# Multi-layer graph neural network forward pass, pipelined across a batch of graphs

A Trainium2 kernel in raw Bass, and a series of changes to it. Each change is traced through the code, then its result is given.

The kernel runs a multi-layer graph network over `GRAPHS` graphs as a software pipeline: turn `g` does the light layers of graph `g + 1`, the heavy message-passing and gate layer of graph `g`, and the last attention layer of graph `g - 1`. `run` emits the same sequence of turns for the tensor, vector, scalar and gpsimd engines, partly as a `Fori` loop, while the sync engine has its own sequence that fetches the next graph and stores the finished one. Inputs alternate between two `x_in` halves, and most other buffers are single and reused for each graph. Within the turns, engines are ordered by counting semaphores whose wait values, the setup waits aside, are computed from the graph number. They cover both data being ready and a buffer being free for its next graph.

## The inputs

The reference program's inputs, by name, type and shape:

~~~text
x: float32 [16, 512, 128]
adj: float32 [16, 512, 512]
nodemask: float32 [16, 512]
L0_gnn_W: float32 [128, 128]
L0_gnn_b: float32 [128]
L1_gnn_W: float32 [128, 128]
L1_gnn_b: float32 [128]
L1_gnn_alpha: float32 [1]
L2_gnn_w_se: float32 [3, 128]
L2_gnn_b_se: float32 [3]
L2_gnn_conv1_w: float32 [128, 128, 1]
L2_gnn_bn1_g: float32 [128]
L2_gnn_bn1_b: float32 [128]
L2_gnn_bn1_m: float32 [128]
L2_gnn_bn1_v: float32 [128]
L2_gnn_conv2_w: float32 [128, 128, 17]
L2_gnn_bn2_g: float32 [128]
L2_gnn_bn2_b: float32 [128]
L2_gnn_bn2_m: float32 [128]
L2_gnn_bn2_v: float32 [128]
L2_gnn_w_msg: float32 [128, 128]
L2_gnn_b_msg: float32 [128]
L2_gnn_w_ih: float32 [384, 256]
L2_gnn_b_ih: float32 [384]
L2_gnn_w_hh: float32 [384, 128]
L2_gnn_b_hh: float32 [384]
L3_gnn_W: float32 [128, 128]
L3_gnn_a: float32 [4, 64]
~~~

## The kernel

This version passes the check below. Parts that the changes do not touch are left out, as marked.

~~~python
from contextlib import ExitStack
import concourse.bass as bass
from concourse import mybir
P = 128
F32 = mybir.dt.float32
F32R = mybir.dt.float32r
BF16 = mybir.dt.bfloat16
ALU = mybir.AluOpType
ACT = mybir.ActivationFunctionType
AX = mybir.AxisListType
RMAX = bass.bass_isa.ReduceOp.max
def build_gnn(nc: bass.Bass, x, adj, nodemask, w0, b0, w1, b1, alpha, w_se, b_se, conv1_w, bn1_g, bn1_b,
              bn1_m, bn1_v, conv2_w, bn2_g, bn2_b, bn2_m, bn2_v, w_msg, b_msg, w_ih, b_ih, w_hh, b_hh,
              w3, a3, out):
    GRAPHS, N, D = x.shape
    T = N // P
    TAPS = conv2_w.shape[2]
    PAD = TAPS // 2
    HEADS = a3.shape[0]
    HD = D // HEADS
    SE = w_se.shape[0]
    C = HD + 1
    assert D == P and N == 4 * P and GRAPHS % 2 == 0 and SE == 3
    LN_EPS = 1e-5
    BN_EPS = 1e-5
    ctx = ExitStack()
    with ctx:
        def sb(name, shape, dt=F32):
            return ctx.enter_context(nc.sbuf_tensor(name, shape, dt))
        def sem(name):
            return ctx.enter_context(nc.semaphore(name))
        psum = ctx.enter_context(nc.psum_tensor("psum", [P, 8, N], F32))
        LIGHT, HEAVY, LAST = 0, 2, 5
        def bank(i):
            return psum[:, i, :]
        def tiles(ap, c=P):
            return ap.rearrange("p (t c) -> p t c", c=c)
        ident = sb("ident", [P, P])
        half_pow = sb("half_pow", [P, 8])
        se_nat = sb("se_nat", [SE, P])
        mask_nat = sb("mask_nat", [GRAPHS * T, P])
        mask_sb = sb("mask_sb", [P, GRAPHS * T])
        wT = sb("wT", [P, 3, P])
        NSPLIT = 10 + TAPS
# ... lines 45 to 120 left out
        WX = D + 2 * HEADS
# ... lines 122 to 134 left out
        S = [sb(f"S{i}", [P, T, N], BF16) for i in range(2)]
# ... lines 136 to 186 left out
        h2_hi_ok = sem("h2_hi_ok")
        h2_lo_ok = sem("h2_lo_ok")
        conv1 = sem("conv1")
        c1_ok = sem("c1_ok")
        c1_hi_ok = sem("c1_hi_ok")
        c1_lo_ok = sem("c1_lo_ok")
        s_lin = sem("s_lin")
        s_sq_ok = sem("s_sq_ok")
        s_all = sem("s_all")
        left_f_ok = sem("left_f_ok")
        right_f_ok = sem("right_f_ok")
        lr_hi_ok = sem("lr_hi_ok")
        lr_ok = sem("lr_ok")
        msg_lin = sem("msg_lin")
        msg_b_ok = sem("msg_b_ok")
        msg_ok = sem("msg_ok")
        dist = sem("dist")
        ker_ok = sem("ker_ok")
        kadj_dve = sem("kadj_dve")
        kadj_pool = sem("kadj_pool")
        adj_on_ok = sem("adj_on_ok")
        nmp = sem("nmp")
        n_hi_ok = sem("n_hi_ok")
        n_lo_ok = sem("n_lo_ok")
        conv2 = sem("conv2")
        u_ok = sem("u_ok")
        c_hi_ok = sem("c_hi_ok")
        c_lo_ok = sem("c_lo_ok")
        gru = sem("gru")
        rz_ok = sem("rz_ok")
        q1_ok = sem("q1_ok")
        q2_ok = sem("q2_ok")
        nn_ok = sem("nn_ok")
        hmn_ok = sem("hmn_ok")
        zd_ok = sem("zd_ok")
        xn_ok = sem("xn_ok")
        x3_ok = sem("x3_ok")
        hx_lin = sem("hx_lin")
        hx_ok = sem("hx_ok")
        hsB_ok = sem("hsB_ok")
        mean_lin = sem("mean_lin")
        meanh_ok = sem("meanh_ok")
        ei_lin = sem("ei_lin")
        eh_hi_ok = sem("eh_hi_ok")
        eh_ok = sem("eh_ok")
        ei_rows = sem("ei_rows")
        nei_ok = sem("nei_ok")
        mxl_ok = sem("mxl_ok")
        cB_ok = sem("cB_ok")
        z_ok = sem("z_ok")
        ex_ok = sem("ex_ok")
        ee_ok = sem("ee_ok")
        gf_dve = sem("gf_dve")
        gf_pool = sem("gf_pool")
        gp0_ok = sem("gp0_ok")
        gr_ok = sem("gr_ok")
        gp1_ok = sem("gp1_ok")
        gp2_ok = sem("gp2_ok")
        all_sum = sem("all_sum")
        bf_ok = sem("bf_ok")
        S_ok = sem("S_ok")
        head_sum = sem("head_sum")
        sf_ok = sem("sf_ok")
        v1_ok = sem("v1_ok")
        v2_ok = sem("v2_ok")
        ue_ok = sem("ue_ok")
        tot_ok = sem("tot_ok")
        flag_ok = sem("flag_ok")
        den_ok = sem("den_ok")
        rec_ok = sem("rec_ok")
        fm_ok = sem("fm_ok")
        xf_ok = sem("xf_ok")
        o1_ok = sem("o1_ok")
        o_ok = sem("o_ok")
        x_v = x.rearrange("g (t p) d -> g p t d", p=P)
        adj_v = adj.rearrange("g (t p) m -> g p t m", p=P)
        out_v = out.rearrange("g (t p) d -> g p t d", p=P)
        def wide(col):
            return col.unsqueeze(2).broadcast_to([P, T, D])
        def run(eng, turn, light):
            light(0, 0, 0)
            turn(0, 0, 0, True, True, False)
            turn(1, 1, 1, True, True, True)
            with eng.Fori(0, GRAPHS // 2 - 2, 1) as k:
                turn(2 * k + 2, 0, k + 1, True, True, True)
                turn(2 * k + 3, 1, k + 2, True, True, True)
            turn(GRAPHS - 2, 0, GRAPHS // 2 - 1, True, True, True)
            turn(GRAPHS - 1, 1, 0, False, True, True)
            turn(GRAPHS, 0, 0, False, False, True)
        block = ctx.enter_context(nc.Block())
        @block.sync
        def _(sp):
            def fetch(q, b):
                sp.dma_start(a_nat[:, :, :], adj_v[q]).then_inc(a_loaded, 16)
                sp.dma_start(x_in[b][:, :, :], x_v[q]).then_inc(x_loaded[b], 16)
            fetch(0, 0)
            def load(dst, src):
                sp.dma_start(dst, src).then_inc(set_loaded, 16)
            load(wnat[:, 0, :], w0)
            load(wnat[:, 1, :], w1)
            load(wnat[:, 2, :], w_msg)
            load(wnat[:, 3, :], conv1_w.rearrange("o i k -> o (i k)"))
            load(wnat[:, 4:10, :], w_ih.rearrange("(r o) (c i) -> o r c i", o=P, c=2))
            load(wnat[:, 10:13, :], w_hh.rearrange("(r o) i -> o r i", o=P))
            load(c2nat, conv2_w.rearrange("o i k -> o (i k)"))
            load(se_nat[:, :], w_se)
            load(mask_nat[:, :], nodemask.rearrange("g (t p) -> (g t) p", p=P))
            load(wx[:, 0:D], w3)
            for i, v in enumerate((bn1_g, bn1_b, bn1_m, bn1_v)):
                load(bn[:, 0, i:i + 1], v.unsqueeze(1))
            for i, v in enumerate((bn2_g, bn2_b, bn2_m, bn2_v)):
                load(bn[:, 1, i:i + 1], v.unsqueeze(1))
            load(b0B[:, :], b0.partition_broadcast(P))
            load(b1B[:, :], b1.partition_broadcast(P))
            load(bmB[:, :], b_msg.partition_broadcast(P))
            load(alphaB[:, :], alpha.partition_broadcast(P))
            load(aB[:, :, :, :], a3.rearrange("h (s d) -> h s d", s=2).partition_broadcast(P))
            sp.wait_ge(set_pool, 1)
            for q in range(3):
                load(bse[32 * q:32 * q + SE, :], b_se.unsqueeze(1))
                row = slice(32 * q, 32 * q + 1)
                load(br_a[row, 0:D], b_ih[2 * D:3 * D].unsqueeze(0))
                load(br_a[row, D:3 * D], b_ih[0:2 * D].unsqueeze(0))
                load(br_b[row, D:4 * D], b_hh.unsqueeze(0))
            def value(v):
                return v if isinstance(v, int) else sp.snap(v)
            def turn(g, b, light, last):
                if light:
                    turned4, read, before = value(4 * (g + 1)), value(g + 1), value(g)
                    sp.wait_ge(set_pool, 1)
                    sp.wait_ge(a_turned, turned4)
                    sp.wait_ge(rowsum_ok, read)
                    sp.wait_ge(x1_ok, before)
                    fetch(g + 1, 1 - b)
                if last:
                    sp.wait_ge(set_pool, 1)
                    sp.wait_ge(o_ok, g)
                    sp.dma_start(out_v[g - 1], o_sb[:, :, :]).then_inc(stored, 16)
            turn(0, 0, True, False)
            turn(1, 1, True, True)
            with sp.Fori(2, GRAPHS - 3, 2) as g:
                turn(g, 0, True, True)
                turn(g + 1, 1, True, True)
            turn(GRAPHS - 2, 0, True, True)
            for g in range(GRAPHS - 1, GRAPHS + 1):
                turn(g, 0, False, True)
            sp.wait_ge(stored, 16 * GRAPHS)
        LOADS = 10 + 8 + 5 + 12
        @block.gpsimd
        def _(pool):
            pool.memset(bse[:, :], 0.0)
            pool.memset(br_a, 0.0)
            pool.memset(br_b, 0.0).then_inc(set_pool, 1)
            pool.memset(ident[:, :], 0.0).then_inc(set_pool, 1)
            pool.wait_ge(set_pool, 2)
            pool.affine_select(out=ident[:, :], in_=ident[:, :], compare_op=ALU.not_equal, fill=1.0, base=0,
                               pattern=[[-1, P]], channel_multiplier=1).then_inc(set_pool, 1)
            pool.memset(half_pow[:, :], -0.5).then_inc(set_pool, 1)
            pool.memset(w_se_pad[:, :], 0.0)
            pool.memset(w_ei[:, :], 0.0)
            pool.memset(ones[:, :], 1.0)
            pool.memset(br[:, :], 0.0)
            pool.memset(ones3[:, :], 0.0)
            pool.memset(neg_sq[:, :], 0.0)
            for t in (c1_hi, c1_lo):
                pool.memset(t[:, 0:PAD].bitcast(F32), 0.0)
                ins = pool.memset(t[:, PAD + N:2 * PAD + N].bitcast(F32), 0.0)
            ins.then_inc(set_pool, 1)
            pool.wait_ge(set_pool, 5)
            for q in range(3):
                pool.memset(ones3[32 * q:32 * q + 1, :], 1.0)
                ins = pool.memset(neg_sq[0:SE, 32 * q + 3:32 * q + 5], -1.0)
            ins.then_inc(set_pool, 1)
            pool.wait_ge(set_dve, 1)
            pool.tensor_tensor(bn_rs[:, :], bn_ve[:, :], half_pow[:, 0:2], ALU.pow).then_inc(set_pool, 1)
            def norm(i, q):
                pool.wait_ge(ln_ve_ok[i], q + 1)
                pool.wait_ge(ln_nm_ok[i], q)
                pool.wait_ge(h_ok[i], q)
                pool.tensor_tensor(ln_rs[i][:, :], ln_ve[i][:, :], half_pow[:, 0:T], ALU.pow).then_inc(ln_rs_ok[i], 1)
            def dis_pow(q):
                pool.wait_ge(degs_ok, 2 * (q + 1))
                pool.wait_ge(dmask_ok, q)
                pool.wait_ge(y1_ok, q)
                pool.tensor_tensor(dis[:, :, :].rearrange("p a t -> p (a t)"),
                                   degs[:, :, :].rearrange("p a t -> p (a t)"), half_pow[:, :], ALU.pow
                                   ).then_inc(dis_ok, 1)
            def scale_g0(q):
                pool.wait_ge(t0_ok, q + 1)
                pool.wait_ge(dis_ok, q + 1)
                pool.wait_ge(agg0, q)
                pool.wait_ge(y0_ok, q)
                pool.tensor_tensor(g0[:, :, :], t0[:, :, :], wide(dis[:, 0, :]), ALU.mult).then_inc(g0_ok, 1)
            def scale_y0(q):
                pool.wait_ge(y0_ok, q + 1)
                pool.wait_ge(dmask_ok, q + 1)
                pool.wait_ge(x1_ok, q)
                pool.tensor_tensor(y0[:, :, :], y0[:, :, :], wide(dmask[:, :]), ALU.mult).then_inc(y0m_ok, 1)
            def residual1(q):
                pool.wait_ge(r0_ok, q + 1)
                pool.wait_ge(x1_ok, q + 1)
                pool.wait_ge(x2_ok, q)
                pool.tensor_tensor(r0[:, :, :], r0[:, :, :], x1[:, :, :], ALU.add).then_inc(r1_ok, 1)
            def kernel_adj(q, b, j):
                pool.wait_ge(ker_ok, 4 * q + j + 1)
                pool.wait_ge(aT_dve, 2 * (q + 1))
                pool.wait_ge(nmp, q)
                pool.tensor_tensor(kadj[:, j, :], ker[:, j % 2, :], aT[b][:, j, :], ALU.mult).then_inc(kadj_pool, 1)
            def residual2(q, b):
                pool.wait_ge(nn_ok, q + 1)
                pool.wait_ge(x2_ok, q + 1)
                pool.wait_ge(x3_ok, q)
                pool.tensor_tensor(xn[:, :, :], nn[:, :, :], x2[b][:, :, :], ALU.add).then_inc(xn_ok, 1)
            def mean_col(q):
                pool.wait_ge(set_pool, 1)
                pool.wait_ge(hT_ok[3], q + 1)
                pool.wait_ge(mean_lin, q)
                pool.tensor_scalar(hsB[:, :], ones[:, :], hsum[:, 0:1], 1.0 / N, ALU.mult, ALU.mult).then_inc(hsB_ok, 1)
            def guard(q):
                pool.wait_ge(set_pool, 1)
                pool.wait_ge(mxl_ok, q + 1)
                pool.wait_ge(ex_ok, q)
                pool.partition_all_reduce(cB[:, :], mxl[:, :], P, RMAX).then_inc(cB_ok, 1)
            def weigh_f(q):
                pool.wait_ge(ee_ok, q + 1)
                pool.wait_ge(gr_ok, q)
                pool.wait_ge(gp0_ok, q)
                pool.tensor_tensor(gf[:, :, :, 1, 0:HD], hx[:, :, 0:D].rearrange("p t (h d) -> p t h d", d=HD),
                                   ee[:, 1, :, :].unsqueeze(3).broadcast_to([P, T, HEADS, HD]), ALU.mult
                                   ).then_inc(gf_pool, 1)
            def third_part(q):
                pool.wait_ge(gp1_ok, q + 1)
                pool.wait_ge(head_sum, 4 * q)
                flat = "p t h s c -> p (t h s c)"
                pool.tensor_tensor(gp[2][:, :, :, :, :].rearrange(flat), gf[:, :, :, :, :].rearrange(flat),
                                   gp[1][:, :, :, :, :].rearrange(flat), ALU.subtract).then_inc(gp2_ok, 1)
            def fallback(q, b):
                pool.wait_ge(flag_ok, q + 1)
                pool.wait_ge(meanh_ok, q + 1)
                pool.wait_ge(xf_ok, q)
                pool.tensor_tensor(fm[:, :, :].rearrange("p t (h d) -> p h t d", d=HD),
                                   flag[:, :, :].unsqueeze(3).broadcast_to([P, HEADS, T, HD]),
                                   meanh[:, :].rearrange("p (h d) -> p h d", d=HD).unsqueeze(2).broadcast_to([P, HEADS, T, HD]),
                                   ALU.mult).then_inc(fm_ok, 1)
                pool.wait_ge(fm_ok, q + 1)
                pool.wait_ge(o_ok, q)
                pool.tensor_tensor(fm[:, :, :], fm[:, :, :], x3[b][:, :, :], ALU.add).then_inc(xf_ok, 1)
            def weigh_e(q):
                pool.wait_ge(sf_ok, 4 * (q + 1))
                pool.wait_ge(ee_ok, q + 1)
                pool.wait_ge(o_ok, q)
                pool.tensor_tensor(ue[:, :, :, :], sf[:, :, :, 0, :],
                                   ee[:, 2, :, :].rearrange("p t h -> p h t").unsqueeze(3).broadcast_to([P, HEADS, T, C]),
                                   ALU.mult).then_inc(ue_ok, 1)
            def light_a(q):
                dis_pow(q)
                norm(0, q)
            def light_only(q, b, k):
                light_a(q)
                scale_g0(q)
                scale_y0(q)
                norm(1, q)
                residual1(q)
            def turn(g, b, k, light, heavy, last):
                if heavy:
                    norm(2, g)
                if light:
                    light_a(g + 1)
                if last:
                    norm(3, g - 1)
                    mean_col(g - 1)
                    guard(g - 1)
                if heavy:
                    kernel_adj(g, b, 1)
                if last:
                    weigh_f(g - 1)
                if light:
                    scale_g0(g + 1)
                if heavy:
                    kernel_adj(g, b, 3)
                if last:
                    third_part(g - 1)
                if light:
                    scale_y0(g + 1)
                    norm(1, g + 1)
                    residual1(g + 1)
                if last:
                    weigh_e(g - 1)
                    fallback(g - 1, 1 - b)
                if heavy:
                    residual2(g, b)
            run(pool, turn, light_only)
        @block.scalar
        def _(act):
            def norm(i, q, src):
                act.wait_ge(ln_nm_ok[i], q + 1)
                act.wait_ge(ln_rs_ok[i], q + 1)
                act.wait_ge(turned[i], q)
                if i == 2:
                    act.wait_ge(hmn_ok, q)
                for t in range(T):
                    ins = act.activation(h[i][:, t, :], src[:, t, :], ACT.Relu, bias=ln_nm[i][:, t:t + 1],
                                         scale=ln_rs[i][:, t:t + 1])
                ins.then_inc(h_ok[i], 1)
            def take_aT(q, b, j, warm=True):
                act.wait_ge(a_turned, 4 * q + j + 1)
                if warm:
                    act.wait_ge(adj_on_ok, q - 1)
                    act.wait_ge(kadj_dve, 2 * (q - 1))
                    act.wait_ge(kadj_pool, 2 * (q - 1))
                act.activation(aT[b][:, j, :], bank(LIGHT + j % 2), ACT.Copy).then_inc(aT_act, 1)
            def take_hT(i, q, at, used):
                act.wait_ge(turned[i], q + 1)
                act.wait_ge(used, q)
                if i == 2:
                    act.wait_ge(u_ok, q)
                    act.wait_ge(h2_lo_ok, q)
                    act.wait_ge(s_lin, q)
                if i == 3:
                    act.wait_ge(hsB_ok, q)
                    act.activation(hT[i][:, :], bank(at), ACT.Copy, accum_out=hsum[:, 0:1]).then_inc(hT_ok[i], 1)
                else:
                    act.activation(hT[i][:, :], bank(at), ACT.Copy).then_inc(hT_ok[i], 1)
            def take_c1(q):
                act.wait_ge(conv1, q + 1)
                act.wait_ge(c_lo_ok, q)
                act.activation(c1[:, :], bank(HEAVY + 1), ACT.Relu, bias=bn_sh[:, 0:1]).then_inc(c1_ok, 1)
            def square_s(q):
                act.wait_ge(s_lin, q + 1)
                act.wait_ge(lr_ok, 2 * q)
                act.activation(s_sq[:, :], bank(HEAVY + 2), ACT.Square, bias=bse[:, 0:1]).then_inc(s_sq_ok, 1)
            def sides(q):
                act.wait_ge(s_all, q + 1)
                act.wait_ge(lr_ok, 2 * q)
                act.activation(left_f[:, :], bank(HEAVY + 2), ACT.Identity, bias=left_sc[:, 1:2],
                               scale=left_sc[:, 0:1]).then_inc(left_f_ok, 1)
                act.activation(right_f[:, :], bank(HEAVY + 2), ACT.Identity, bias=right_sc[:, 1:2],
                               scale=right_sc[:, 0:1]).then_inc(right_f_ok, 1)
            def relu_msg(q):
                act.wait_ge(msg_b_ok, q + 1)
                act.wait_ge(nmp, q)
                act.activation(msg[:, :, :], msg_b, ACT.Relu).then_inc(msg_ok, 1)
            def exps(q, js):
                for j in js:
                    act.wait_ge(dist, 4 * q + j + 1)
                    act.wait_ge(kadj_pool if j % 2 else kadj_dve, 2 * q + j // 2)
                    act.activation(ker[:, j % 2, :], bank(HEAVY + 2 * (1 - j % 2)), ACT.Exp).then_inc(ker_ok, 1)
            def take_n(q):
                act.wait_ge(nmp, q + 1)
                act.wait_ge(gru, 4 * q)
                act.activation(n_hi[:, :], bank(HEAVY + 2), ACT.Copy).then_inc(n_hi_ok, 1)
            def relu_conv(q):
                act.wait_ge(u_ok, q + 1)
                act.wait_ge(gru, 4 * q)
                act.activation(c_hi[:, :], u[:, :], ACT.Relu).then_inc(c_hi_ok, 1)
            def gates(q, t):
                act.wait_ge(gru, 4 * q + t + 1)
                act.wait_ge(zd_ok, q)
                act.activation(rz[:, t, :], bank(HEAVY + t % 3)[:, D:3 * D], ACT.Tanh, scale=0.5).then_inc(rz_ok, 1)
            def new_gate(q):
                act.wait_ge(q2_ok, 4 * (q + 1))
                act.wait_ge(xn_ok, q)
                act.activation(nn[:, :, :], q2[:, :, :], ACT.Tanh).then_inc(nn_ok, 1)
            def take_hx(q):
                for i in range(2):
                    act.wait_ge(hx_lin, 2 * q + i + 1)
                    act.wait_ge(S_ok, 4 * q)
                    act.wait_ge(gf_dve, q)
                    act.wait_ge(gf_pool, q)
                    act.activation(hx[:, 2 * i:2 * i + 2, :], tiles(bank(LAST + 1 + i)[:, 0:2 * WX], WX), ACT.Copy
                                   ).then_inc(hx_ok, 1)
            def take_mean(q):
                act.wait_ge(mean_lin, q + 1)
                act.wait_ge(fm_ok, q)
                act.activation(meanh[:, :], bank(LAST)[:, 0:P], ACT.Copy).then_inc(meanh_ok, 1)
            def take_ei(q):
                act.wait_ge(ei_lin, q + 1)
                act.wait_ge(ei_rows, 4 * q)
                act.activation(eh[:, :], bank(LAST), ACT.Copy).then_inc(eh_hi_ok, 1)
# ... lines 566 to 584 left out
            def second_part(q):
                act.wait_ge(gr_ok, q + 1)
                act.activation(gp[1][:, :, :, :, :].rearrange(flat), gf[:, :, :, :, :].rearrange(flat), ACT.Copy
                               ).then_inc(gp1_ok, 1)
# ... lines 589 to 607 left out
            act.wait_ge(set_dve, 9)
            def turn(g, b, k, light, heavy, last):
                a, z_ = g + 1, g - 1
                if heavy:
                    norm(2, g, x2[b])
                if light:
                    take_aT(a, 1 - b, 0)
                if heavy:
                    take_hT(2, g, HEAVY, msg_lin)
                if light:
                    norm(0, a, x_in[1 - b])
                if last:
                    norm(3, z_, x3[1 - b])
                if heavy:
                    take_c1(g)
                    square_s(g)
                if light:
                    take_aT(a, 1 - b, 2)
                if last:
                    take_hT(3, z_, LAST, ei_lin)
                if heavy:
                    sides(g)
                if last:
                    take_hx(z_)
                    take_mean(z_)
                    take_ei(z_)
                if heavy:
                    relu_msg(g)
                    exps(g, (0, 1))
                if light:
                    take_hT(0, a, LIGHT, lin0)
                if last:
                    exp_e(z_)
                    take_rows(z_, (0, 1))
                    first_part(z_)
                if heavy:
                    exps(g, (2, 3))
                if last:
                    take_rows(z_, (2, 3))
                    second_part(z_)
                    take_all(z_)
                    take_head(z_, 0)
                if light:
                    norm(1, a, x1)
                if last:
                    take_head(z_, 1)
                if light:
                    take_hT(1, a, LIGHT + 1, lin1)
                if last:
                    take_head(z_, 2)
                if heavy:
                    take_n(g)
                if last:
                    take_head(z_, 3)
                if heavy:
                    relu_conv(g)
                    for t in range(T):
                        gates(g, t)
                    new_gate(g)
            run(act, turn, light_only)
        @block.tensor
        def _(pe):
            pe.wait_ge(set_dve, 3)
            def turn_weight(i, src, n=P):
                return pe.transpose(bank(i // 4)[:, (i % 4) * P:(i % 4) * P + n], src, ident[0:n, 0:n])
            for i in range(3):
                turn_weight(i, wnat[:, i, :])
            turn_weight(3, se_nat[:, :], SE)
            turn_weight(4, mask_nat[:, :], GRAPHS * T)
            turn_weight(5, wnat[:, 3, :])
            for n, r in enumerate((2, 0, 1)):
# ... lines 679 to 686 left out
            def split_mm(dst, wh, wl, mh, ml, start, stop):
                pe.matmul(dst, wh, mh, start=start, stop=False, skip_group_check=True)
                pe.matmul(dst, wh, ml, start=False, stop=False, skip_group_check=True)
                return pe.matmul(dst, wl, mh, start=False, stop=stop, skip_group_check=True)
# ... lines 691 to 721 left out
            def light1(q, b):
                pe.wait_ge(aT_act, 2 * (q + 1))
                turn_h(0, q, LIGHT)
            def light2(q, b):
                pe.wait_ge(aT_dve, 2 * (q + 1))
                linear(LIGHT + 1, 0, wT[:, 0, :], lin0, q)
            def light3(q, b):
                pe.wait_ge(g0_ok, q + 1)
                aggregate(LIGHT, b, g0, agg0)
            def light4(q, b):
                pe.wait_ge(t0_ok, q + 1)
                turn_h(1, q, LIGHT + 1)
            def light5(q, b):
                pe.wait_ge(y0_ok, q + 1)
                linear(LIGHT, 1, wT[:, 1, :], lin1, q)
            def light6(q, b):
                pe.wait_ge(g1_ok, q + 1)
                aggregate(LIGHT + 1, b, g1, agg1)
            B0, B1, B2 = HEAVY, HEAVY + 1, HEAVY + 2
            def do_conv1(q):
                pe.wait_ge(h2_lo_ok, q + 1)
                split_mm(bank(B1), w_hi[:, 0, :], w_lo[:, 0, :], h2_hi[:, :], h2_lo[:, :], True, True
                         ).then_inc(conv1, 1)
            def do_s(q):
                pe.wait_ge(hT_ok[2], q + 1)
                pe.matmul(bank(B2), w_se_pad[:, :], hT[2][:, :], start=True, stop=False, skip_group_check=True
                          ).then_inc(s_lin, 1)
            def do_sq(q):
                pe.wait_ge(s_sq_ok, q + 1)
                pe.matmul(bank(B2), neg_sq[:, :], s_sq[:, :], start=False, stop=True, skip_group_check=True
                          ).then_inc(s_all, 1)
# ... lines 753 to 810 left out
            def do_mean(q):
                pe.wait_ge(hsB_ok, q + 1)
                pe.matmul(bank(C0)[:, 0:P], hsB[:, :], wx[:, 0:D], start=True, stop=True, skip_group_check=True
                          ).then_inc(mean_lin, 1)
            def do_ei(q):
                pe.wait_ge(meanh_ok, q + 1)
                pe.matmul(bank(C0), w_ei[:, :], hT[3][:, :], start=True, stop=True, skip_group_check=True
                          ).then_inc(ei_lin, 1)
# ... lines 819 to 860 left out
            def light_only(q, b, k):
                turn_a(q, b, k, range(T))
                for f in (light1, light2, light3, light4, light5, light6):
                    f(q, b)
            def turn(g, b, k, light, heavy, last):
                a, al, z_ = g + 1, 1 - b, g - 1
                if heavy:
                    pe.wait_ge(q2_ok, 4 * g)
                    turn_h(2, g, B0)
                if light:
                    turn_a(a, al, k, (0, 1))
                if last:
                    pe.wait_ge(sf_ok, 4 * z_)
# ... lines 874 to 877 left out
                if light:
                    turn_a(a, al, k, (2, 3))
                if last:
                    do_hx(z_)
# ... lines 882 to 887 left out
                if light:
                    light1(a, al)
                if heavy:
                    do_conv2_gate(g)
# ... lines 892 to 895 left out
                if light:
                    light2(a, al)
                if heavy:
                    do_conv2(g, range(2, 4))
# ... lines 900 to 904 left out
                if light:
                    light3(a, al)
                if last:
                    do_all(z_, al)
                    do_head(z_, 0)
                if light:
                    light4(a, al)
                if heavy:
                    do_conv2(g, range(7, 10))
                if last:
                    do_head(z_, 1)
                if light:
                    light5(a, al)
                if heavy:
                    do_conv2(g, range(10, 13))
# ... lines 920 to 923 left out
                if light:
                    light6(a, al)
                if heavy:
                    do_conv2(g, range(13, TAPS))
# ... lines 928 to 931 left out
            def do_conv2_gate(q):
                pe.wait_ge(c1_ok, q + 1)
            run(pe, turn, light_only)
        @block.vector
        def _(dve):
# ... lines 937 to 977 left out
            for q in range(3):
                dve.tensor_copy(w_se_pad[:, 32 * q:32 * q + SE], bank(0)[:, 3 * P:3 * P + SE])
            dve.tensor_copy(mask_sb[:, :], bank(1)[:, 0:GRAPHS * T])
            split = psum[:, :, :].rearrange("p b n -> p (b n)")[:, 5 * P:(5 + NSPLIT) * P]
            dve.tensor_copy(w_hi[:, :, :].rearrange("p a o -> p (a o)"), split).then_inc(set_dve, 1)
# ... lines 983 to 989 left out
            def norm(i, q, src):
                dve.wait_ge(ln_mv_ok[i], q)
                for t in range(T):
                    ins = dve.bn_stats(ln_st[i][:, t, :], src[:, t, :])
                ins.then_inc(ln_st_ok[i], 1)
                dve.wait_ge(set_pool, 1)
                dve.wait_ge(ln_st_ok[i], q + 1)
                dve.wait_ge(ln_nm_ok[i], q)
                dve.wait_ge(ln_ve_ok[i], q)
                for t in range(T):
                    ins = dve.bn_aggr(ln_mv[i][:, t, :], ln_st[i][:, t, :])
                ins.then_inc(ln_mv_ok[i], 1)
                dve.wait_ge(ln_mv_ok[i], q + 1)
                dve.wait_ge(ln_rs_ok[i], q)
                dve.tensor_scalar(ln_ve[i][:, :], ln_mv[i][:, :, 1], LN_EPS, None, ALU.add).then_inc(ln_ve_ok[i], 1)
            def shift(i, q):
                dve.wait_ge(ln_rs_ok[i], q + 1)
                dve.wait_ge(h_ok[i], q)
                dve.scalar_tensor_tensor(out=ln_nm[i][:, :], in0=ln_mv[i][:, :, 0], scalar=-1.0, in1=ln_rs[i][:, :],
                                         op0=ALU.mult, op1=ALU.mult).then_inc(ln_nm_ok[i], 1)
# ... lines 1010 to 1036 left out
            def self0(q):
                dve.wait_ge(agg0, q + 1)
                dve.wait_ge(g0_ok, q + 1)
                dve.wait_ge(y0m_ok, q)
                dve.tensor_tensor(y0[:, :, :], tiles(bank(LIGHT)), g0[:, :, :], ALU.add).then_inc(y0_ok, 1)
            def add0(q, b):
                dve.wait_ge(y0m_ok, q + 1)
                dve.wait_ge(h_ok[1], q)
                dve.wait_ge(r1_ok, q)
                dve.wait_ge(h_ok[0], q + 1)
                dve.scalar_tensor_tensor(out=x1[:, :, :], in0=y0[:, :, :], scalar=0.0, in1=x_in[b][:, :, :],
                                         op0=ALU.max, op1=ALU.add).then_inc(x1_ok, 1)
                dve.wait_ge(x1_ok, q + 1)
            def split1(q):
                dve.wait_ge(lin1, q + 1)
                dve.wait_ge(r1_ok, q)
                dve.wait_ge(agg1, q)
                dve.scalar_tensor_tensor(out=r0[:, :, :], in0=tiles(bank(LIGHT)), scalar=alpha_eff[:, 0:1],
                                         in1=b1B[:, :].unsqueeze(1).broadcast_to([P, T, D]), op0=ALU.mult, op1=ALU.add
                                         ).then_inc(r0_ok, 1)
                dve.tensor_tensor(g1[:, :, :], tiles(bank(LIGHT)), wide(dis[:, 1, :]), ALU.mult).then_inc(g1_ok, 1)
# ... lines 1058 to 1103 left out
            def split_n(q):
                dve.wait_ge(n_hi_ok, q + 1)
                dve.tensor_tensor(n_lo[:, :], bank(HEAVY + 2), n_hi[:, :].bitcast(F32), ALU.subtract
                                  ).then_inc(n_lo_ok, 1)
# ... lines 1108 to 1161 left out
            def weigh_e(q):
                dve.wait_ge(ee_ok, q + 1)
                dve.wait_ge(gr_ok, q)
                dve.wait_ge(gp0_ok, q)
                dve.tensor_tensor(gf[:, :, :, 0, 0:HD], hx[:, :, 0:D].rearrange("p t (h d) -> p t h d", d=HD),
                                  ee[:, 0, :, :].unsqueeze(3).broadcast_to([P, T, HEADS, HD]), ALU.mult)
                for s in range(2):
                    ins = dve.tensor_copy(gf[:, :, :, s, HD], ee[:, s, :, :])
                ins.then_inc(gf_dve, 1)
            def rest(q):
                dve.wait_ge(gp0_ok, q + 1)
                dve.wait_ge(gp2_ok, q)
                flat = "p t h s c -> p (t h s c)"
                dve.tensor_tensor(gf[:, :, :, :, :].rearrange(flat), gf[:, :, :, :, :].rearrange(flat),
                                  gp[0][:, :, :, :, :].rearrange(flat), ALU.subtract).then_inc(gr_ok, 1)
            def masks(q, b, i):
                dve.wait_ge(nei_ok, 4 * q + i + 1)
                dve.wait_ge(adj_on_ok, q + 1)
                if i >= 2:
                    dve.wait_ge(head_sum, 4 * q + i - 1)
                else:
                    dve.wait_ge(head_sum, 4 * q)
                for j in range(T):
                    ins = dve.scalar_tensor_tensor(out=S[i % 2][:, j, :], in0=nei[:, i, :],
                                                   scalar=hx[:, j, D + i:D + i + 1], in1=adj_on[b][:, j, :],
                                                   op0=ALU.is_lt, op1=ALU.mult)
                ins.then_inc(S_ok, 1)
# ... lines 1189 to 1201 left out
                dve.wait_ge(den_ok, q)
                dve.tensor_tensor(tot[:, :, :, :], tot[:, :, :, :], ue[:, :, :, :], ALU.add).then_inc(tot_ok, 1)
                dve.wait_ge(tot_ok, q + 1)
                dve.wait_ge(fm_ok, q)
                dve.tensor_scalar(flag[:, :, :], tot[:, :, :, HD], 0.0, None, ALU.is_equal).then_inc(flag_ok, 1)
                dve.wait_ge(flag_ok, q + 1)
                dve.wait_ge(rec_ok, q)
                dve.tensor_tensor(den[:, :, :], tot[:, :, :, HD], flag[:, :, :], ALU.add).then_inc(den_ok, 1)
                dve.wait_ge(den_ok, q + 1)
                dve.reciprocal(rec[:, :, :], den[:, :, :]).then_inc(rec_ok, 1)
            def finish(q):
                dve.wait_ge(rec_ok, q + 1)
                dve.wait_ge(o_ok, q)
                dve.tensor_tensor(o1, tot[:, :, :, 0:HD],
                                  rec[:, :, :].unsqueeze(3).broadcast_to([P, HEADS, T, HD]), ALU.mult
                                  ).then_inc(o1_ok, 1)
                dve.wait_ge(o1_ok, q + 1)
                dve.wait_ge(xf_ok, q + 1)
                dve.wait_ge(stored, 16 * q)
                dve.tensor_tensor(o_sb[:, :, :].rearrange("p t (h d) -> p h t d", d=HD), o1,
                                  fm[:, :, :].rearrange("p t (h d) -> p h t d", d=HD), ALU.add).then_inc(o_ok, 1)
            def light_only(q, b, k):
                degrees(q, b, k)
                take_aT(q, b, 1, False)
                take_aT(q, b, 3, False)
                norm(0, q, x_in[b])
                mask_dis(q)
                shift(0, q)
                bias0(q)
                self0(q)
                add0(q, b)
                norm(1, q, x1)
                shift(1, q)
                split1(q)
                add1(q, b, False)
                dve.wait_ge(x2_ok, q + 1)
            def turn(g, b, k, light, heavy, last):
                a, al, z_ = g + 1, 1 - b, g - 1
                if heavy:
                    dve.wait_ge(x2_ok, g + 1)
                    norm(2, g, x2[b])
                if light:
                    degrees(a, al, k)
                if heavy:
                    shift(2, g)
                if light:
                    norm(0, a, x_in[al])
                    mask_dis(a)
                    take_aT(a, al, 1)
                    shift(0, a)
                if last:
                    norm(3, z_, x3[al])
                if heavy:
                    split_h2(g)
                if last:
                    shift(3, z_)
                if heavy:
                    split_c1(g)
                if light:
                    take_aT(a, al, 3)
                if heavy:
                    split_lr(g)
                    bias_msg(g)
                if last:
                    local_max(z_)
                    split_ei(z_)
                if heavy:
                    kernel_adj(g, b, 0)
                if last:
                    exponents(z_)
                    weigh_e(z_)
                if light:
                    bias0(a)
                if heavy:
                    kernel_adj(g, b, 2)
                    adjacent(g, b, last)
                if last:
                    rest(z_)
                    masks(z_, al, 0)
                    masks(z_, al, 1)
                if light:
                    self0(a)
                    add0(a, al)
                    norm(1, a, x1)
                if last:
                    masks(z_, al, 2)
                if light:
                    shift(1, a)
                if last:
                    masks(z_, al, 3)
                if light:
                    split1(a)
                if heavy:
                    split_n(g)
                if light:
                    add1(a, al)
                if last:
                    combine(z_)
                if heavy:
                    add_conv(g)
                    split_conv(g)
                if last:
                    finish(z_)
                if heavy:
                    for t in range(T):
                        gates(g, t)
                    mix(g)
                    add2(g, b, last)
            run(dve, turn, light_only)
_INS = ['x', 'adj', 'nodemask', 'L0_gnn_W', 'L0_gnn_b', 'L1_gnn_W', 'L1_gnn_b', 'L1_gnn_alpha', 'L2_gnn_w_se',
        'L2_gnn_b_se', 'L2_gnn_conv1_w', 'L2_gnn_bn1_g', 'L2_gnn_bn1_b', 'L2_gnn_bn1_m', 'L2_gnn_bn1_v',
        'L2_gnn_conv2_w', 'L2_gnn_bn2_g', 'L2_gnn_bn2_b', 'L2_gnn_bn2_m', 'L2_gnn_bn2_v', 'L2_gnn_w_msg',
        'L2_gnn_b_msg', 'L2_gnn_w_ih', 'L2_gnn_b_ih', 'L2_gnn_w_hh', 'L2_gnn_b_hh', 'L3_gnn_W', 'L3_gnn_a']
def kernel(**inputs):
    import numpy as _np
    import concourse.bacc as _bacc
    from concourse import mybir as _mybir
    from concourse.bass_utils import run_bass_kernel_spmd as _run
    nc = _bacc.Bacc("TRN2", target_bir_lowering=False, num_devices=1)
    arrays, args = {}, []
    for name in _INS:
        a = _np.ascontiguousarray(inputs[name])
        arrays[f"in_{name}_dram"] = a
        args.append(nc.dram_tensor(f"in_{name}_dram", a.shape, _mybir.dt.from_np(a.dtype), kind="ExternalInput").ap())
    shape = inputs['x'].shape
    args.append(nc.dram_tensor("out_0_dram", shape, _mybir.dt.float32, kind="ExternalOutput").ap())
    build_gnn(nc, *args)
    r = _run(nc, [arrays], core_ids=[0])
    return r.results[0]["out_0_dram"]
~~~

## The check

Each version is built for the chip and then run in the instruction-level simulator with its race detector on. The run must end, and the outputs must be finite and agree with the reference within bounds. A version can fail by a data race (a PSUM bank conflict among them), a semaphore race, a deadlock, NaN or inf, wrong values, a read of memory that it has not written, or a refusal by the build. The simulator fills memory that was never written with NaN and refuses most reads of bytes that still belong to an earlier tile.

## Change 1, to the kernel above

~~~diff
--- before.py
+++ after.py
@@ -266,11 +266,9 @@
         def run(eng, turn, light):
             light(0, 0, 0)
             turn(0, 0, 0, True, True, False)
-            turn(1, 1, 1, True, True, True)
-            with eng.Fori(0, GRAPHS // 2 - 2, 1) as k:
+            with eng.Fori(0, GRAPHS // 2 - 1, 1) as k:
+                turn(2 * k + 1, 1, k + 1, True, True, True)
                 turn(2 * k + 2, 0, k + 1, True, True, True)
-                turn(2 * k + 3, 1, k + 2, True, True, True)
-            turn(GRAPHS - 2, 0, GRAPHS // 2 - 1, True, True, True)
             turn(GRAPHS - 1, 1, 0, False, True, True)
             turn(GRAPHS, 0, 0, False, False, True)
         block = ctx.enter_context(nc.Block())
~~~

The change moves turn 1 and turn `GRAPHS - 2` into the `Fori` loop in `run`, whose pairs now start at an odd turn. Two things are to be checked: whether the loop and the turns outside it run each `g` once with its former `b` and `k`, and whether waits computed from `2 * k + 1` and `2 * k + 2` match the increments the other engines have made.

The old sequence is turn 0, turn 1, the pairs `2 * k + 2` and `2 * k + 3`, then `GRAPHS - 2`; it covers each of these turns once because the end of `Fori` is exclusive. The new loop has k from 0 to GRAPHS // 2 - 2, so its pairs run from turn 1 to turn GRAPHS - 2. Odd turns keep `b` = 1 and even turns 0. Turn 1 gets `k + 1` = 1, turn 3 gets 2, and turn GRAPHS - 2 gets GRAPHS // 2 - 1, the former arguments. All flags are True in every folded turn.

Wait values count graphs. In turn `2 * k + 1`, `residual1(g + 1)` handles graph 2k + 2 and waits for `x1_ok` 2k + 3; `add0` raises it once per graph, and graphs 0 to 2k + 2 make 2k + 3. The next turn needs and gets 2k + 4.

The sync engine's `sp.wait_ge(o_ok, g)` is met by `finish(z_)` of graph g - 1 in turn g, which brings `o_ok` to g whichever loop holds that turn. Every wait finds the same count.

Verdict: it passes the check.

Result: the version passed the check.

## Change 2, on top of change 1

~~~diff
--- before.py
+++ after.py
@@ -321,11 +321,9 @@
                     sp.wait_ge(o_ok, g)
                     sp.dma_start(out_v[g - 1], o_sb[:, :, :]).then_inc(stored, 16)
             turn(0, 0, True, False)
-            turn(1, 1, True, True)
-            with sp.Fori(2, GRAPHS - 3, 2) as g:
-                turn(g, 0, True, True)
-                turn(g + 1, 1, True, True)
-            turn(GRAPHS - 2, 0, True, True)
+            with sp.Fori(0, GRAPHS // 2 - 1, 1) as k:
+                turn(2 * k + 1, 1, True, True)
+                turn(2 * k + 2, 0, True, True)
             for g in range(GRAPHS - 1, GRAPHS + 1):
                 turn(g, 0, False, True)
             sp.wait_ge(stored, 16 * GRAPHS)
~~~

The change folds the sync engine's turns 1 and `GRAPHS - 2` into a loop over `k` that runs turns `2 * k + 1` and `2 * k + 2`. Two things are to be checked: whether every `fetch` and every `out_v` store is issued exactly once into the right `x_in` half, and whether `value` yields the right `a_turned`, `rowsum_ok` and `x1_ok` counts for those expressions.

`fetch(0, 0)` and turn 0's `fetch(1, 1)` come first. The loop then has k from 0 to GRAPHS // 2 - 2, the bounds `run` already uses for turns 1 to GRAPHS - 2. Turn `2 * k + 1` has `b` = 1 and calls `fetch` for graph 2k + 2 into half 0; turn `2 * k + 2` has `b` = 0 and fetches graph 2k + 3 into half 1. Vector reads `x_in[al]` with `al` = `1 - b`, so even graphs are read from half 0 and odd ones from half 1. The loop stores graphs 0 to GRAPHS - 3 and the closing range stores the last two, which makes 16 * GRAPHS on `stored`.

`value` passes integers through and snaps every other expression. For turn `2 * k + 1` the three values are 8k + 8, 2k + 2 and 2k + 1; for `2 * k + 2` they are 8k + 12, 2k + 3 and 2k + 2.

`take_aT` shows four `a_turned` counts per graph, so 4(g + 1) covers graphs 0 to g before `a_nat` is overwritten. The half being refilled last held graph g - 1, which `add0` read before `x1_ok` reached g. Both counts fit.

Verdict: it passes the check.

Result: the version passed the check.

## Change 3, on top of change 2

~~~diff
--- before.py
+++ after.py
@@ -266,9 +266,11 @@
         def run(eng, turn, light):
             light(0, 0, 0)
             turn(0, 0, 0, True, True, False)
-            with eng.Fori(0, GRAPHS // 2 - 1, 1) as k:
-                turn(2 * k + 1, 1, k + 1, True, True, True)
+            turn(1, 1, 1, True, True, True)
+            with eng.Fori(0, GRAPHS // 2 - 2, 1) as k:
                 turn(2 * k + 2, 0, k + 1, True, True, True)
+                turn(2 * k + 3, 1, k + 2, True, True, True)
+            turn(GRAPHS - 2, 0, GRAPHS // 2 - 1, True, True, True)
             turn(GRAPHS - 1, 1, 0, False, True, True)
             turn(GRAPHS, 0, 0, False, False, True)
         block = ctx.enter_context(nc.Block())
@@ -469,6 +471,8 @@
                 if last:
                     weigh_e(g - 1)
                     fallback(g - 1, 1 - b)
+                if light:
+                    residual1(g + 1)
                 if heavy:
                     residual2(g, b)
             run(pool, turn, light_only)
@@ -1277,15 +1281,15 @@
                     masks(z_, al, 1)
                 if light:
                     self0(a)
+                if last:
+                    masks(z_, al, 2)
+                if light:
                     add0(a, al)
                     norm(1, a, x1)
                 if last:
-                    masks(z_, al, 2)
+                    masks(z_, al, 3)
                 if light:
                     shift(1, a)
-                if last:
-                    masks(z_, al, 3)
-                if light:
                     split1(a)
                 if heavy:
                     split_n(g)
~~~

The change restores the peeled turns in `run`, adds a `residual1` call after `fallback`, and moves `masks` 2 before `add0` and `masks` 3 before `shift(1, a)`. Two things are to be checked: whether `r0` and `r1_ok` hold what their readers expect with both `residual1` calls, and whether the `head_sum` that `masks` 3 awaits can arrive before `shift(1, a)` runs.

`residual1` adds `x1` into `r0` in place and raises `r1_ok`. Gpsimd's turn now calls it after `norm(1, g + 1)` and again after the `last` block. In turn 0 `last` is False, so the two calls for graph 1 are adjacent. Both wait for `r0_ok` 2, `x1_ok` 2 and `x2_ok` 1, all met once the first call runs, and neither waits for `r1_ok`.

Thus the second call reads `r0` with no semaphore ordering it after the first call's write, which is a race. The Trainium skill's "GPSIMD Engine Reference" says completion gates only what waits on the instruction's semaphore and does not hold back the next Pool instruction. The values suffer too: `r0` gets `x1` twice, and `r1_ok` goes from 1 to 3 where readers count one per graph.

`masks` 3 holds a second fault. In turn 1 it waits for `head_sum` 2, thus for `do_head(0, 1)`, which follows `light4(2)` and its transpose of `h[1]`; scalar writes `h[1]` only after `shift(1, 2)`, now behind `masks` 3. `masks` is not called in turn 0, so the race is met first.

Verdict: it fails with a data race.

Result: the version failed with a data race.

~~~text
RaceCondition: Single-core race (core 0)
READ(r0) without proper synchronization with prior op WRITE(r0) which is Pool instruction #43, but this READ is only synchronized with Pool instructions through #42.
Prior Instruction I-255 :  PL TensorTensor wait:S[x2_ok]>=1 out=[dt.float32@r0_set:[[512, 128], [1, 512]]] in=[dt.float32@r0_set:[[512, 128], [1, 512]], dt.float32@x1_set:[[512, 128], [1, 512]]] op=AluOpType.add  update:S[r1_ok]++1
Current Instruction I-259 :  PL TensorTensor wait:S[x2_ok]>=1 out=[dt.float32@r0_set:[[512, 128], [1, 512]]] in=[dt.float32@r0_set:[[512, 128], [1, 512]], dt.float32@x1_set:[[512, 128], [1, 512]]] op=AluOpType.add  update:S[r1_ok]++1
~~~

## Change 4, to the kernel above

~~~diff
--- before.py
+++ after.py
@@ -323,11 +323,9 @@
                     sp.wait_ge(o_ok, g)
                     sp.dma_start(out_v[g - 1], o_sb[:, :, :]).then_inc(stored, 16)
             turn(0, 0, True, False)
-            turn(1, 1, True, True)
-            with sp.Fori(2, GRAPHS - 3, 2) as g:
-                turn(g, 0, True, True)
-                turn(g + 1, 1, True, True)
-            turn(GRAPHS - 2, 0, True, True)
+            with sp.Fori(1, GRAPHS - 2, 2) as g:
+                turn(g, 1, True, True)
+                turn(g + 1, 0, True, True)
             for g in range(GRAPHS - 1, GRAPHS + 1):
                 turn(g, 0, False, True)
             sp.wait_ge(stored, 16 * GRAPHS)
~~~

The change folds the sync engine's turns 1 and `GRAPHS - 2` into a loop over `g` from 1 in steps of 2. Two things are to be checked: whether the bound `GRAPHS - 2` makes the loop run each turn from 1 to `GRAPHS - 2` once, and whether each `fetch` with the new `b` fills the `x_in` half that the compute engines read for that graph.

`GRAPHS` is even by the `assert`, so `GRAPHS - 2` is even while the loop's g takes the odd values 1, 3 and so on. The largest odd value below the bound is GRAPHS - 3, and its iteration ends with turn GRAPHS - 2. The GRAPHS / 2 - 1 iterations therefore run turns 1 to GRAPHS - 2 once each, between turn 0 and the closing range's two turns. `out_v[g - 1]` is written for every graph from 0 to GRAPHS - 1, and `stored` reaches 16 * GRAPHS.

Turn g calls `fetch(g + 1, 1 - b)`. For odd g, `b` is 1, so an even graph goes to `x_in[0]`; for even g, `b` is 0, so an odd graph goes to `x_in[1]`. In `run`, `turn(1, 1, 1, ...)` and `turn(2 * k + 3, 1, ...)` also give odd turns `b` = 1, and vector's `norm(0, a, x_in[al])` reads half `1 - b` for graph g + 1.

The waits depend on g alone. Turn 1 waits for `a_turned` 8, `rowsum_ok` 2 and `x1_ok` 1; that last count says `add0` has finished with graph 0, the previous content of half 0. Each fetch lands in a free half and is read from it.

Verdict: it passes the check.

Result: the version passed the check.

## Change 5, on top of change 4

~~~diff
--- before.py
+++ after.py
@@ -266,11 +266,9 @@
         def run(eng, turn, light):
             light(0, 0, 0)
             turn(0, 0, 0, True, True, False)
-            turn(1, 1, 1, True, True, True)
-            with eng.Fori(0, GRAPHS // 2 - 2, 1) as k:
+            with eng.Fori(0, GRAPHS // 2 - 1, 1) as k:
+                turn(2 * k + 1, 1, k + 1, True, True, True)
                 turn(2 * k + 2, 0, k + 1, True, True, True)
-                turn(2 * k + 3, 1, k + 2, True, True, True)
-            turn(GRAPHS - 2, 0, GRAPHS // 2 - 1, True, True, True)
             turn(GRAPHS - 1, 1, 0, False, True, True)
             turn(GRAPHS, 0, 0, False, False, True)
         block = ctx.enter_context(nc.Block())
@@ -1288,6 +1286,7 @@
                 if last:
                     masks(z_, al, 3)
                 if light:
+                    shift(1, a)
                     split1(a)
                 if heavy:
                     split_n(g)
~~~

The change folds turns 1 and `GRAPHS - 2` into the loop in `run` and adds a `shift(1, a)` call before `split1(a)`, keeping the earlier one. Two things are to be checked: whether the loop runs each turn once with its former `b` and `k`, and whether both writes of `ln_nm[1]` and their `ln_nm_ok[1]` increments stay ordered with scalar's `norm(1, a, x1)`.

The loop in `run` now has k from 0 to GRAPHS // 2 - 2 and runs turns 1 to GRAPHS - 2; odd turns have `b` = 1, even ones 0, and `k + 1` gives 1 for turns 1 and 2 and GRAPHS // 2 - 1 for turn GRAPHS - 2. These are the former arguments, so the first place holds. Turn 0 stays outside the loop.

In vector's turn 0 `last` is False, so nothing separates `shift(1, a)` from the added one; both have a = 1. Each waits for `ln_rs_ok[1]` 2 and `h_ok[1]` 1, then writes `ln_nm[1]`. Neither waits for `ln_nm_ok[1]`, so no semaphore orders the second write after the first: two unordered writes of one buffer, a race.

The second write stores equal numbers, but its increment does harm. `light_only` leaves `ln_nm_ok[1]` at 1 and turn 0 now brings it to 3. In turn 1 scalar's `norm(1, a, x1)` for graph 2 waits for 3, already met before `shift(1, 2)`, so a stale bias can be read. That lies a turn later; the double write in turn 0 is met first.

Verdict: it fails with a data race.

Result: the version failed with a data race.

~~~text
RaceCondition: Single-core race (core 0)
WRITE(ln_nm1) without proper synchronization with prior op WRITE(ln_nm1) which is DVE instruction #121, but this WRITE is only synchronized with DVE instructions through #120.
Prior Instruction I-3555 : DVE TensorScalarPtr wait:S[h_ok1]>=1 out=[dt.float32@ln_nm1_set:[[4, 128], [1, 4]]] in=[dt.float32@ln_mv1_set:[[8, 128], [2, 4]], -1, dt.float32@ln_rs1_set:[[4, 128], [1, 4]]] op0=AluOpType.mult reverse0=False op1=AluOpType.mult reverse1=False apply_transpose=False is_tensor_scalar_addr=False is_scalar_tensor_tensor=True is_tensor_tensor_scan=False negate_second_output=False  update:S[ln_nm_ok1]++1
[cut]
~~~

## Change 6, on top of change 4

~~~diff
--- before.py
+++ after.py
@@ -266,11 +266,9 @@
         def run(eng, turn, light):
             light(0, 0, 0)
             turn(0, 0, 0, True, True, False)
-            turn(1, 1, 1, True, True, True)
-            with eng.Fori(0, GRAPHS // 2 - 2, 1) as k:
+            with eng.Fori(0, GRAPHS // 2 - 1, 1) as k:
+                turn(2 * k + 1, 1, k + 1, True, True, True)
                 turn(2 * k + 2, 0, k + 1, True, True, True)
-                turn(2 * k + 3, 1, k + 2, True, True, True)
-            turn(GRAPHS - 2, 0, GRAPHS // 2 - 1, True, True, True)
             turn(GRAPHS - 1, 1, 0, False, True, True)
             turn(GRAPHS, 0, 0, False, False, True)
         block = ctx.enter_context(nc.Block())
@@ -471,6 +469,8 @@
                 if last:
                     weigh_e(g - 1)
                     fallback(g - 1, 1 - b)
+                if light:
+                    residual1(g + 1)
                 if heavy:
                     residual2(g, b)
             run(pool, turn, light_only)
@@ -1279,15 +1279,15 @@
                     masks(z_, al, 1)
                 if light:
                     self0(a)
+                if last:
+                    masks(z_, al, 2)
+                if light:
                     add0(a, al)
                     norm(1, a, x1)
                 if last:
-                    masks(z_, al, 2)
+                    masks(z_, al, 3)
                 if light:
                     shift(1, a)
-                if last:
-                    masks(z_, al, 3)
-                if light:
                     split1(a)
                 if heavy:
                     split_n(g)
~~~

The change folds peeled turns into the loop in `run`, adds a `residual1` call after `fallback`, and moves `masks` 2 before `add0` and `masks` 3 before `shift(1, a)`. Two things are to be checked: whether `masks` 3 can get its `head_sum` before `shift(1, a)` raises `ln_nm_ok[1]`, and whether `r0` and `r1_ok` are right for their readers with both `residual1` calls.

`masks` with `i` = 3 waits for `head_sum` at `4 * q + i - 1`. In turn 1, now the loop's first, z_ = 0 and a = 2, so it needs 2, hence `do_head(z_, 1)`. The tensor engine issues that after `light4(a, al)`, whose `turn_h(1, q, LIGHT + 1)` transposes `h[1]`. Scalar's `norm(1, a, x1)` writes `h[1]` after `ln_nm_ok[1]` 3, which `shift(1, a)` raises, and vector now issues it behind `masks` 3. That is a closed circle, but in turn 1; in turn 0 `last` is False and no `masks` runs.

Turn 0 meets the other place first. Gpsimd calls `residual1(1)` after `norm(1, g + 1)` and, with the `last` block skipped, at once again. Both calls wait for `r0_ok` 2, `x1_ok` 2 and `x2_ok` 1. Neither waits for `r1_ok`, the count that marks the first call's write of `r0` as complete.

The second call therefore reads `r0` unordered with the write just before it, a data race. It also adds `x1` a second time and brings `r1_ok` to 3 after two graphs, where `split1` and `add0` count one per graph.

Verdict: it fails with a data race.

Result: the version failed with a data race.

~~~text
RaceCondition: Single-core race (core 0)
READ(r0) without proper synchronization with prior op WRITE(r0) which is Pool instruction #43, but this READ is only synchronized with Pool instructions through #42.
Prior Instruction I-253 :  PL TensorTensor wait:S[x2_ok]>=1 out=[dt.float32@r0_set:[[512, 128], [1, 512]]] in=[dt.float32@r0_set:[[512, 128], [1, 512]], dt.float32@x1_set:[[512, 128], [1, 512]]] op=AluOpType.add  update:S[r1_ok]++1
Current Instruction I-257 :  PL TensorTensor wait:S[x2_ok]>=1 out=[dt.float32@r0_set:[[512, 128], [1, 512]]] in=[dt.float32@r0_set:[[512, 128], [1, 512]], dt.float32@x1_set:[[512, 128], [1, 512]]] op=AluOpType.add  update:S[r1_ok]++1
~~~

## Change 7, on top of change 2

~~~diff
--- before.py
+++ after.py
@@ -266,9 +266,11 @@
         def run(eng, turn, light):
             light(0, 0, 0)
             turn(0, 0, 0, True, True, False)
-            with eng.Fori(0, GRAPHS // 2 - 1, 1) as k:
-                turn(2 * k + 1, 1, k + 1, True, True, True)
+            turn(1, 1, 1, True, True, True)
+            with eng.Fori(0, GRAPHS // 2 - 2, 1) as k:
                 turn(2 * k + 2, 0, k + 1, True, True, True)
+                turn(2 * k + 3, 1, k + 2, True, True, True)
+            turn(GRAPHS - 2, 0, GRAPHS // 2 - 1, True, True, True)
             turn(GRAPHS - 1, 1, 0, False, True, True)
             turn(GRAPHS, 0, 0, False, False, True)
         block = ctx.enter_context(nc.Block())
~~~

The change takes turn 1 and turn `GRAPHS - 2` out of the loop in `run` and pairs an even turn with the following odd one. Two things are to be checked: whether the compute engines run each turn once with the right `b` and `k`, and whether their semaphore counts still agree with the sync engine, whose loop pairs an odd turn with the following even one.

`run` now calls turn 1 with `b` = 1 and `k` = 1, then for k from 0 to GRAPHS // 2 - 3 the turns `2 * k + 2` and `2 * k + 3`, then GRAPHS - 2. The loop ends at turn GRAPHS - 3, so turns 1 to GRAPHS - 2 occur once each. Turn 2 gets (0, 1) and turn 3 gets (1, 2), which the version it starts from produces as `2 * k + 2` at k = 0 and `2 * k + 1` at k = 1. Turn GRAPHS - 2 gets 0 and GRAPHS // 2 - 1 in both, and all flags are True.

The sync engine waits for counts of graphs. Its turn 2, inside its first iteration, needs `a_turned` 12 and `x1_ok` 2 before `fetch(3, 1)`. `turn_a` handles graph 2 in compute turn 1, making three graphs of four, and `add0` handles graph 1 in turn 0.

The store then waits for `o_ok` 2, which `finish(z_)` of graph 1 raises in compute turn 2. The fetch of graph 3, needed by that same compute turn, is issued ahead of this wait, so the pairings form no circle and the counts agree.

Verdict: it passes the check.

Result: the version passed the check.

## Change 8, on top of change 4

~~~diff
--- before.py
+++ after.py
@@ -266,11 +266,9 @@
         def run(eng, turn, light):
             light(0, 0, 0)
             turn(0, 0, 0, True, True, False)
-            turn(1, 1, 1, True, True, True)
-            with eng.Fori(0, GRAPHS // 2 - 2, 1) as k:
+            with eng.Fori(0, GRAPHS // 2 - 1, 1) as k:
+                turn(2 * k + 1, 1, k + 1, True, True, True)
                 turn(2 * k + 2, 0, k + 1, True, True, True)
-                turn(2 * k + 3, 1, k + 2, True, True, True)
-            turn(GRAPHS - 2, 0, GRAPHS // 2 - 1, True, True, True)
             turn(GRAPHS - 1, 1, 0, False, True, True)
             turn(GRAPHS, 0, 0, False, False, True)
         block = ctx.enter_context(nc.Block())
~~~

The change folds turns 1 and `GRAPHS - 2` into the loop in `run`, so the compute engines pair turns as the sync engine does. Two things are to be checked: whether `k + 1` is the `k` that both turns of an iteration need in `degrees` and `turn_a`, and whether wait values built from `2 * k + 1` hold in the first iteration, formerly the constant turn 1.

`degrees(a, al, k)` and `turn_a(a, al, k, ...)` get their `k` from `turn`, for graph a = g + 1. The version it starts from passes 0 for graphs 0 and 1, then `turn(1, 1, 1, ...)` for graph 2, `k + 1` for turn `2 * k + 2` and `k + 2` for turn `2 * k + 3`: in every case a // 2. The new iteration handles graphs 2k + 2 and 2k + 3, and half of either, rounded down, is `k + 1`. The last iteration, k = GRAPHS // 2 - 2, gives GRAPHS // 2 - 1 for turn GRAPHS - 2, its former constant.

At k = 0 the first turn has g = 1, a = 2 and z_ = 0. Gpsimd's `norm(2, g)` waits for `ln_ve_ok[2]` 2, raised for graph 0 in turn 0 and for graph 1 in this turn. Scalar's `take_aT` asks `adj_on_ok` for `q - 1` = 1 and `kadj_pool` for 2, both from graph 0. The reuse wait `dve.wait_ge(o_ok, q)` in `finish(z_)` evaluates to 0.

These are the integers of the constant turn 1, and its flags were True, True, True like the loop's. The sync engine's counts depend on g alone, so each first-iteration wait is met.

Verdict: it passes the check.

Result: the version passed the check.
